# A change to a kernel

A Trainium2 kernel in raw Bass. Each change is traced through the code before it is run; then its result is given, and at the end why.

## The inputs

From the reference program:

~~~python
kernel_name = 'mk_macaron_d2_jaxref_r8_a1fea6'
~~~

The reference program's inputs, by name, type and shape:

~~~text
L0_attn_x: float32 [2, 1024, 128]
L0_attn_Wq: float32 [128, 128]
L0_attn_bq: float32 [128]
L0_attn_Wk: float32 [128, 128]
L0_attn_bk: float32 [128]
L0_attn_Wv: float32 [128, 1024]
L0_attn_bv: float32 [1024]
L0_attn_gamma: float32 [128]
L0_attn_beta: float32 [128]
L0_ffn_W_r: float32 [128, 128]
L0_ffn_W_k: float32 [128, 128]
L0_ffn_W_v: float32 [128, 128]
L0_ffn_mu_r: float32 [128]
L0_ffn_mu_k: float32 [128]
L1_attn_Wq: float32 [128, 128]
L1_attn_Wk: float32 [128, 128]
L1_attn_Wv: float32 [128, 128]
L1_attn_Wbeta: float32 [8, 128]
L1_attn_bbeta: float32 [8]
L1_attn_Walpha: float32 [8, 128]
L1_attn_balpha: float32 [8]
L1_attn_Wo: float32 [128, 128]
L1_attn_bo: float32 [128]
L1_ffn_Wr: float32 [128, 16]
L1_ffn_br: float32 [16]
L1_ffn_W1: float32 [16, 128, 128]
L1_ffn_b1: float32 [16, 128]
L1_ffn_g1: float32 [16, 128]
L1_ffn_be1: float32 [16, 128]
L1_ffn_W2: float32 [16, 128, 128]
L1_ffn_b2: float32 [16, 128]
~~~

## The kernel

This version passes the check below. Parts that the changes do not touch are left out, as marked.

~~~python
from contextlib import ExitStack
import concourse.bass as bass
from concourse import mybir
F32 = mybir.dt.float32
BF16 = mybir.dt.bfloat16
I32 = mybir.dt.int32
ACT = mybir.ActivationFunctionType
ALU = mybir.AluOpType
AX = mybir.AxisListType
P = 128
B, S = 2, 1024
NT = B * S // P
TB = NT // B
NH, DK = 8, 16
# ... lines 15 to 41 left out
def build(nc, A):
    with ExitStack() as ctx:
# ... lines 44 to 71 left out
        stat = sb("stat", [P, NT, 6])
# ... lines 73 to 75 left out
        ps = ctx.enter_context(nc.psum_tensor("ps", [P, 8, 512], F32))
# ... lines 77 to 126 left out
        s_b1 = sem("b1_parts_ready")
        s_b1row = sem("b1_rows_loaded")
        s_clean = sem("rows_cleared")
        s_get, s_ge = sem("g1_be1_turned"), sem("g1_be1_in")
        s_wv = sem("wv_loaded")
        s_wvs = sem("summed_wv_ready")
        class Steps:
            def __init__(self, eng, s):
                self.eng, self.s, self.n = eng, s, 0
            def mark(self, ins):
                ins.then_inc(self.s, 1)
                self.n += 1
                return self.n
            def step(self, ins):
                self.eng.wait_ge(self.s, self.mark(ins))
            def advance(self, chain):
                if chain.last:
                    self.eng.wait_ge(self.s, chain.last)
                chain.last = next(chain.steps, None)
                return chain.last is None
# ... lines 147 to 152 stand in the diff
        def keep_clock(pe, bank, n):
            for _ in range(n):
                pe.matmul(ps[:, bank, :], zerob[:, 0:P], zerob[:, :], start=True, stop=True)
        def bc(ap, shape):
            return ap.to_broadcast(shape)
        class Norm:
            stat = sem("norm_stats")
            xl_v, xl_a = sem("norm_xl_by_vector"), sem("norm_xl_by_scalar")
            tp = sem("norm_turned")
            xt_v, xt_a = sem("norm_xt_by_vector"), sem("norm_xt_by_scalar")
            def __init__(self, first, stride=1):
                self.first, self.stride = first, stride
            def before(self, half):
                return self.first + self.stride * half
        rstd = small[:, 0, 0:NT]
        nmr = small[:, 1, 0:NT]
        mean = small[:, 2, 0:NT]
        def rsqrt(vs, out, v, n, at=12, ti=0):
            y, t, hv = small[:, at, 0:n], small[:, at + 1, 0:n], small[:, at + 2, 0:n]
            yield vs.mark(nc.vector.tensor_scalar(smalli[:, ti, 0:n], v.bitcast(I32), 1, None, ALU.logical_shift_right))
# ... lines 173 to 179 left out
        def norm_vector_stats(dve, vs, n, half, double):
            lo, hi = TB * half, TB * (half + 1)
            for t in range(lo, hi):
                ins = nc.vector.bn_stats(stat[:, t, :], x[:, t, :])
                if t % 2 and t < hi - 1:
                    yield 0
            yield vs.mark(ins)
            me, mo = stat[:, lo:hi, 1], stat[:, lo:hi, 4]
            ve, vo = stat[:, lo:hi, 2], stat[:, lo:hi, 5]
            d, d2, v, v4 = (small[:, i, 0:TB] for i in (4, 5, 6, 7))
            nc.vector.tensor_tensor(d, me, mo, ALU.subtract)
            nc.vector.tensor_tensor(v, ve, vo, ALU.add)
            yield vs.mark(nc.vector.tensor_tensor(mean[:, lo:hi], me, mo, ALU.add))
            nc.vector.tensor_scalar(mean[:, lo:hi], mean[:, lo:hi], 0.5, None, ALU.mult)
            yield vs.mark(nc.vector.tensor_tensor(d2, d, d, ALU.mult))
            yield vs.mark(nc.vector.scalar_tensor_tensor(out=v4, in0=v, scalar=4.0 / P, in1=d2, op0=ALU.mult, op1=ALU.add))
            yield vs.mark(nc.vector.tensor_scalar(v, v4, 0.25, EPS, ALU.mult, ALU.add))
            r = rstd[:, lo:hi]
            yield from rsqrt(vs, r, v, TB)
            if double:
                u, r2 = small[:, 8, 0:TB], small[:, 9, 0:TB]
                yield vs.mark(nc.vector.tensor_tensor(d2, r, r, ALU.mult))
                yield vs.mark(nc.vector.scalar_tensor_tensor(out=u, in0=v4, scalar=0.25, in1=d2, op0=ALU.mult, op1=ALU.mult))
                yield vs.mark(nc.vector.tensor_scalar(u, u, EPS, None, ALU.add))
                yield from rsqrt(vs, r2, u, TB)
                yield vs.mark(nc.vector.tensor_tensor(r, r, r2, ALU.mult))
            nc.vector.scalar_tensor_tensor(out=nmr[:, lo:hi], in0=mean[:, lo:hi], scalar=-1.0, in1=r,
                                           op0=ALU.mult, op1=ALU.mult).then_inc(n.stat, 1)
            for t in range(lo, hi, 2):
                ins = nc.vector.tensor_scalar(xl[:, t, :], x[:, t, :], mean[:, t:t + 1], rstd[:, t:t + 1],
                                              ALU.subtract, ALU.mult)
                if t < hi - 2:
                    yield 0
            ins.then_inc(n.xl_v, 1)
        def norm_scalar_apply(act, n, half):
            act.wait_ge(n.stat, n.before(half) + 1)
# ... lines 216 to 219 left out
        def norm_tensor(pe, n, half):
            pe.wait_ge(n.xl_v, n.before(half) + 1)
            pe.wait_ge(n.xl_a, n.before(half) + 1)
            for g in range(2):
                if n.before(half):
                    pe.wait_ge(n.xt_a if g == 0 else n.xt_v, n.before(half))
                for j in range(4):
                    ins = pe.transpose(ps[:, 6 + g, j * P:(j + 1) * P], xl[:, TB * half + 4 * g + j, :], cc("ident"))
                ins.then_inc(n.tp, 1)
        def xt_out(half, g, permuted):
            if permuted:
                v = xt[:, half, PAD:PAD + S].rearrange("c (j r) -> c j r", j=8)[:, :, 64 * g:64 * g + 64]
                return v
            return xt[:, half, PAD + 512 * g:PAD + 512 * (g + 1)]
        def norm_xt_in(g, permuted):
            if permuted:
                return ps[:, 6 + g, :].rearrange("c (r j) -> c j r", j=8)
            return ps[:, 6 + g, :]
        def norm_scalar_xt(act, n, half, permuted=False, affine=False):
            act.wait_ge(n.tp, 2 * n.before(half) + 1)
            if affine:
                ins = nc.scalar.activation(xt_out(half, 0, permuted), norm_xt_in(0, permuted), ACT.Identity,
                                           bias=wc("beta"), scale=wc("gamma"))
# ... lines 243 to 248 stand in the diff
                ins = nc.vector.tensor_scalar(xt_out(half, 1, permuted), norm_xt_in(1, permuted), wc("gamma"),
                                              wc("beta"), ALU.mult, ALU.add)
            else:
                ins = nc.vector.tensor_copy(xt_out(half, 1, permuted), norm_xt_in(1, permuted))
            ins.then_inc(n.xt_v, 1)
        class Ffn:
            def __init__(self, f, places, k_banks, r_banks, v_banks):
                self.signals(f)
                self.banks = {"k": k_banks, "r": r_banks, "v": v_banks}
                self.xd, self.xr, self.xk = ([arena_f(places[b][i], S) for b in range(B)] for i in range(3))
                self.relu_, self.ka_, self.gate_, self.t_ = (
                    [arena_f(places[q // 2][i] + 512 * (q % 2), 512) for q in range(2 * B)] for i in range(3, 7))
            def bank(self, name, q):
                return ps[:, self.banks[name][q % 2], :]
            def signals(self, f):
                self.mixed = sem(f"f{f}_mixed")
                self.k, self.r, self.v = sem(f"f{f}_k"), sem(f"f{f}_r"), sem(f"f{f}_v")
                self.relu, self.ka = sem(f"f{f}_relu"), sem(f"f{f}_relu_squared")
                self.rs = sem(f"f{f}_gate")
                self.done = sem(f"f{f}_gated")
        def ffn_vector_mix(dve, vs, n, f, half):
            dve.wait_ge(n.xt_a, n.before(half) + 1)
            dve.wait_ge(n.xt_v, n.before(half) + 1)
# ... lines 272 to 371 left out
        turn_at = {o: i for i, (kind, o, k) in enumerate(ring) if kind == "turn"}
        last_mp = {o: i for i, (kind, o, k) in enumerate(ring) if kind == "mp" and k == 31}
# ... lines 374 to 381 left out
        def att_tensor_project(pe, n, half):
            pe.wait_ge(n.xt_a, n.before(half) + 1)
            pe.wait_ge(n.xt_v, n.before(half) + 1)
            if half == 0:
                pe.wait_ge(s_wvs, 2)
            for i, name in enumerate(("att_q", "att_k")):
# ... lines 388 to 399 left out
        def att_scalar_project(act, half, between=None):
            for i in range(2):
                u = 2 * half + i
                if i and between:
                    between()
# ... lines 405 to 410 left out
                nc.scalar.activation(a_parts[:, half, 3 * i, :], a_f[:, :], ACT.Copy).then_inc(a.p1, 1)
                act.wait_ge(a.r1, u + 1)
                nc.scalar.activation(a_parts[:, half, 3 * i + 1, :], a_r[:, :], ACT.Copy).then_inc(a.p2, 1)
        def att_vector_project(dve, half, between=None):
            for i in range(2):
                u = 2 * half + i
                if i and between:
                    between()
# ... lines 419 to 433 left out
        def att_sync_stack(sp, b, store, quads):
            def to_dram(i):
                for k, made in enumerate((a.p1, a.p2, a.p3)):
# ... lines 437 to 461 left out
        def att_tensor(pe, between):
            class done:
                ring = 0
            def ring_units(upto):
                while done.ring < upto:
# ... lines 467 to 514 left out
            for step in range(NSC // 4):
# ... lines 516 to 523 left out
                between(pe, step)
            values(NSC // 4 - 1)
            turn_out(NO - 1)
        def att_vector(dve, vs, between, in_last_octet):
# ... lines 528 to 534 left out
            def ring_units(upto):
                while done.ring < upto:
# ... lines 537 to 555 left out
                    between(dve, u)
# ... lines 557 to 585 left out
        def att_scalar(act, between):
            for i in range(2 * B):
                act.wait_ge(a.stored[i], 48)
            for n in range(NSC):
                o, step = n // 32, n // 4
                between(act, n)
                if n % 64 == 38:
# ... lines 593 to 595 left out
                    nc.scalar.activation(a_ot[:, 0:512], ps[:, 4, :], ACT.Copy).then_inc(a.ot_a, 1)
# ... lines 597 to 600 left out
            between(act, NSC)
# ... lines 602 to 613 left out
        def att_pool_set(pool):
# ... lines 615 to 620 left out
            pool.wait_ge(n1.stat, n1.before(1) + 1)
            nc.gpsimd.memset(a_ks[96:99, 1, :, :], 1.0).then_inc(a.onesk, 1)
        NTL = 2 * S // P + NE - 1
        NGR = (NTL + 3) // 4
        LEAD = 3
# ... lines 626 to 638 left out
        r_ohb = route_f(1324, 64).bitcast(BF16)
        r_e = [route_f(1388 + 32 * b, 4, TB) for b in range(B)]
        r_slot = [route_f(1452 + 16 * b, 2 * TB).bitcast(I32) for b in range(B)]
        r_tab = [route_f(1484 + 32 * b, 32).bitcast(I32) for b in range(B)]
        r_sel = [route_f(1548 + 64 * b, 2, 32) for b in range(B)]
        r_slotf = route_f(1676, 2 * TB)
        r_end = arena_f(19520, 32, NE)
        r_bias = arena_b(20032, 2, 3, P)
        r_tix = [route_f(1692 + b, 1).bitcast(I32) for b in range(B)]
        r_te = route_f(1694, NE)
        r_tc = route_f(1710, 1)
        t_xg = arena_f(0, B, NGR, 4, P)
        t_y = arena_f(8192, 4, 4, P)
        t_yg = arena_f(10240, B, 2, TB, P)
        t_xt = arena_f(14336, 2, 512)
        t_z = arena_f(15360, 4, 4, P)
        t_a = arena_f(17408, 2, 512)
        t_sq = arena_f(18432, 2, 4, P)
        t_ss = arena_f(19456, 2, 8)
        t_rs = arena_f(19472, 2, 8)
# ... lines 659 to 665 stand in the diff
            base, slot, tab = sem("e_bases"), sem("e_slots"), sem("e_tile_table")
            turned, pick = sem("e_bases_turned"), sem("e_tile_one_hot")
            tix = sem("e_tile_experts")
            got, rows_got = [sem(f"e_bias_rows{b}") for b in range(B)], [sem(f"e_bias_rows_in{b}") for b in range(B)]
            gs, gsel = sem("e_scales_summed"), sem("e_scales_in")
            rows_sent = [sem(f"e_rows_sent{b}") for b in range(B)]
            added = sem("e_x_added")
            def __init__(self, i, b, n):
                self.i, self.b, self.n = i, b, n
                self.sent, self.bias, self.brow = self.rows_sent[b], self.got[b], self.rows_got[b]
                self.turn = i // B + 1
                self.all_sent = 16 * 2 * TB * (i // B + 1)
        class t:
            xg = [sem(f"t_rows_loaded{g}") for g in range(NGR)]
            xt, xtc = sem("t_rows_turned"), sem("t_rows_in")
            h, sq, sqr = sem("t_hidden"), sem("t_squared"), sem("t_squares_summed")
            z, zt, ac = sem("t_normed"), sem("t_normed_turned"), sem("t_gelu")
            y, yc = sem("t_out"), sem("t_out_copied")
            ys = [sem(f"t_out_stored{k}") for k in range(4)]
            yg = [sem(f"t_out_gathered{k}") for k in range(4)]
        def tiles_in(g):
            return min(4, NTL - 4 * (g % NGR))
        def moe_tensor_logits(pe, m):
            n, b = m.n, m.b
            pe.wait_ge(n.xt_a, n.before(b) + 1)
            pe.wait_ge(n.xt_v, n.before(b) + 1)
            for k in range(TB):
                ins = pe.matmul(ps[:, LOGIT_BANKS[b], k * NE:(k + 1) * NE], xt[:, b, PAD + k * P:PAD + (k + 1) * P],
                                wc("router"), start=True, stop=True)
            ins.then_inc(m.logits, 1)
        def moe_tensor_count(pe, m):
            bank = COUNT_BANKS[m.b]
# ... lines 698 to 701 left out
        def moe_tensor_turn_bases(pe, m):
            bank = COUNT_BANKS[m.b]
            pe.wait_ge(m.base, m.i + 1)
            pe.transpose(ps[0:NE, bank, 2 * P:3 * P], r_base[:, 0:NE], cc("ident"))
            pe.transpose(ps[0:NE, bank, 3 * P:4 * P], r_base[:, 1:1 + NE], cc("ident")).then_inc(m.turned, 1)
        def moe_tensor_scales(pe, m):
            bank = LOGIT_BANKS[m.b]
            pe.wait_ge(m.pick, m.i + 1)
            pe.wait_ge(s_ge, 1)
            for k in range(2):
                ins = pe.matmul(ps[:, bank, 256 + 32 * k:288 + 32 * k], ge[:, k, :], r_hot[0:NE, 0, :],
                                start=True, stop=True)
            ins.then_inc(m.gs, 1)
        def moe_vector_gap(dve, vs, m):
            b = m.b
            lg, hit, l2 = r_lg, r_t, r_l2
            m1, m2, d, r = (r_e[b][:, i, :] for i in range(4))
            full = [P, TB, NE]
            dve.wait_ge(m.logits, m.i + 1)
            yield vs.mark(nc.vector.tensor_tensor(lg, ps[:, LOGIT_BANKS[b], 0:TB * NE].rearrange("p (t e) -> p t e", e=NE),
                                                  bc(rc("br").unsqueeze(1), full), ALU.add))
            rank = bc(cc("rank").unsqueeze(1), full)
            src = lg
            for mx, oh in ((m1, r_oh[b][:, 0]), (m2, r_oh[b][:, 1])):
                yield vs.mark(nc.vector.tensor_reduce(mx, src, AX.X, ALU.max))
                yield vs.mark(nc.vector.tensor_tensor(hit, src, bc(mx.unsqueeze(2), full), ALU.is_equal))
                yield vs.mark(nc.vector.tensor_tensor(hit, hit, rank, ALU.mult))
                yield vs.mark(nc.vector.tensor_reduce(r, hit, AX.X, ALU.max))
                yield vs.mark(nc.vector.tensor_tensor(oh, hit, bc(r.unsqueeze(2), full), ALU.is_equal))
                if src is lg:
                    yield vs.mark(nc.vector.scalar_tensor_tensor(out=l2, in0=oh, scalar=-3.0e38, in1=lg, op0=ALU.mult,
                                                                 op1=ALU.add))
                src = l2
            nc.vector.tensor_tensor(d, m1, m2, ALU.subtract).then_inc(m.gap, 1)
            nc.vector.tensor_tensor(r_ohb.rearrange("p (e t) -> p t e", e=NE), r_oh[b][:, 0], r_oh[b][:, 1],
                                    ALU.add).then_inc(m.hot, 1)
        def moe_vector_slots(dve, vs, m):
            b = m.b
            bank = COUNT_BANKS[b]
            ends, before = r_run[:, 15:8 + P:8], r_run[:, 7:P:8]
# ... lines 742 to 744 left out
            yield vs.mark(nc.vector.scalar_tensor_tensor(out=r_n, in0=ends, scalar=P - 1.0, in1=before, op0=ALU.add,
# ... lines 746 to 748 left out
            yield vs.mark(nc.vector.scalar_tensor_tensor(out=r_off, in0=r_base[:, 0:NE], scalar=-1.0, in1=before,
# ... lines 750 to 782 left out
        def moe_scalar_scales(act, m):
            act.wait_ge(m.gs, m.i + 1)
            nc.scalar.activation(r_sel[m.b].rearrange("p a b -> p (a b)"), ps[:, LOGIT_BANKS[m.b], 256:320], ACT.Copy)\
                .then_inc(m.gsel, 1)
        def moe_pool_send(pool, m):
            n, b = m.n, m.b
            pool.wait_ge(n.xl_a, n.before(b) + 1)
            pool.wait_ge(n.xl_v, n.before(b) + 1)
# ... lines 791 to 821 left out
            b, u = m.b, NGR * m.i + g
            if g == 0:
                sp.wait_ge(m.sent, m.all_sent)
            if u >= NGR:
                sp.wait_ge(t.xt, u - NGR + 1)
            k = tiles_in(g)
            sp.dma_start(t_xg[:, b, g, 0:k, :],
                         rows_in[b].rearrange("(j p) c -> p j c", p=P)[:, 4 * g:4 * g + k, :]).then_inc(t.xg[g], 16)
        def moe_sync_bias(sp, m):
            sp.wait_ge(m.bias, 16 * m.turn)
            for i in range(3):
                sp.dma_start(brow[8 * i:8 * i + 8, m.b, :, :, :], r_bias[0:32, :, i, :]).then_inc(m.brow, 16)
        def moe_scalar_store(act, m, g):
            b, u = m.b, NGR * m.i + g
            act.wait_ge(t.yc, u + 1)
            k = tiles_in(g)
            act.dma_start(rows_out[b].rearrange("(j p) c -> p j c", p=P)[:, 4 * g:4 * g + k, :],
                          t_y[:, u % 4, 0:k, :]).then_inc(t.ys[u % 4], 16)
        def moe_sync(sp, pair):
            for m in pair:
# ... lines 842 to 848 stand in the diff
            def turn_in(u):
                m, g = pair[(u - u0) // NGR], (u - u0) % NGR
                pe.wait_ge(t.xg[g], 16 * (m.i + 1))
                if u >= u0 + 2:
                    pe.wait_ge(t.xtc, u - 1)
                for j in range(tiles_in(g)):
                    ins = pe.transpose(ps[:, TURN_IN_BANKS[u % 2], j * P:(j + 1) * P], t_xg[:, m.b, g, j, :], cc("ident"))
                ins.then_inc(t.xt, 1)
            def hidden(u):
                m, g = pair[(u - u0) // NGR], (u - u0) % NGR
                k = tiles_in(g)
                if g == 0:
                    pe.wait_ge(m.tab, m.i + 1)
                    pe.wait_ge(m.brow, 48 * m.turn)
                regs = [pe.alloc_register(f"e{u}_{j}") for j in range(4)]
                pe.load(regs, r_tab[m.b][0:1, 4 * g:4 * g + 4])
                at = [pe.snap(r, min_val=0, max_val=(NE - 1) * P) for r in regs]
                where[u] = regs, at
                pe.wait_ge(t.xtc, u + 1)
                if u >= u0 + 4:
                    pe.wait_ge(t.z, u - 3)
                bank = HIDDEN_BANKS[u % 4]
                pe.matmul(ps[:, bank, :], pick[:, g, :], brow[:, m.b, :, 0, :], start=True, stop=False)
                for j in range(k):
                    ins = pe.matmul(ps[:, bank, j * P:(j + 1) * P], t_xt[:, u % 2, j * P:(j + 1) * P],
                                    w1[:, :, :].rearrange("c e f -> c (e f)")[:, bass.ds(at[j], P)], start=False, stop=(j == k - 1))
                ins.then_inc(t.h, 1)
            def turn(u):
                g = (u - u0) % NGR
                pe.wait_ge(t.z, u + 1)
                for j in range(tiles_in(g)):
                    ins = pe.transpose(ps[:, TURN_BANK, j * P:(j + 1) * P], t_z[:, u % 4, j, :], cc("ident"))
                ins.then_inc(t.zt, 1)
            def out(u):
                m, g = pair[(u - u0) // NGR], (u - u0) % NGR
                k = tiles_in(g)
                pe.wait_ge(t.ac, u + 1)
                if u >= u0 + 1:
                    pe.wait_ge(t.yc, u)
                regs, at = where.pop(u)
                pe.matmul(ps[:, OUT_BANK, :], pick[:, g, :], brow[:, m.b, :, 1, :], start=True, stop=False)
                for j in range(k):
                    ins = pe.matmul(ps[:, OUT_BANK, j * P:(j + 1) * P], t_a[:, u % 2, j * P:(j + 1) * P],
                                    w2[:, :, :].rearrange("c e f -> c (e f)")[:, bass.ds(at[j], P)], start=False, stop=(j == k - 1))
# ... lines 893 to 906 stand in the diff
                    turn_in(u + LEAD + 1)
# ... lines 908 to 914 stand in the diff
                k = tiles_in(u)
                act.wait_ge(t.xt, u + 1)
                if u >= u0 + 2:
                    act.wait_ge(t.h, u - 1)
                nc.scalar.activation(t_xt[:, u % 2, 0:P * k], ps[:, TURN_IN_BANKS[u % 2], 0:P * k], ACT.Copy).then_inc(t.xtc, 1)
            def squares(u):
                k = tiles_in(u)
                act.wait_ge(t.h, u + 1)
                if u >= u0 + 2:
                    act.wait_ge(t.sqr, u - 1)
                nc.scalar.activation(t_sq[:, u % 2, 0:k, :], ps[:, HIDDEN_BANKS[u % 4], 0:P * k].rearrange("p (j f) -> p j f", f=P),
                                     ACT.Square).then_inc(t.sq, 1)
            def gelu(u):
                m, g = pair[(u - u0) // NGR], (u - u0) % NGR
                act.wait_ge(t.zt, u + 1)
                if u >= u0 + 2:
                    act.wait_ge(t.y, u - 1)
                for j in range(tiles_in(g)):
                    k = 4 * g + j
                    ins = nc.scalar.activation(t_a[:, u % 2, j * P:(j + 1) * P], ps[:, TURN_BANK, j * P:(j + 1) * P], ACT.Gelu,
                                               bias=r_sel[m.b][:, 1, k:k + 1], scale=r_sel[m.b][:, 0, k:k + 1])
                ins.then_inc(t.ac, 1)
            def out_in(u):
                k = tiles_in(u)
                act.wait_ge(t.y, u + 1)
                if u >= 4:
                    act.wait_ge(t.ys[u % 4], 16 * (u // 4))
                nc.scalar.activation(t_y[:, u % 4, 0:k, :], ps[:, OUT_BANK, 0:P * k].rearrange("p (j f) -> p j f", f=P), ACT.Copy)\
                    .then_inc(t.yc, 1)
            for u in range(u0, u0 + LEAD + 1):
# ... lines 945 to 950 stand in the diff
                gelu(u)
                if u > u0:
                    store(u - 1)
                if u + LEAD + 1 < last:
                    rows(u + LEAD + 1)
                if u + LEAD < last:
                    squares(u + LEAD)
                out_in(u)
            store(last - 1)
        def moe_vector_tiles(dve, vs, pair, behind):
            u0 = NGR * pair[0].i
            def summed(u):
                k = tiles_in(u)
                dve.wait_ge(t.sq, u + 1)
                nc.vector.tensor_reduce(t_ss[:, u // 2 % 2, 4 * (u % 2):4 * (u % 2) + k], t_sq[:, u % 2, 0:k, :], AX.X, ALU.add)\
                    .then_inc(t.sqr, 1)
            def rstds(u):
                k = 4 + tiles_in(u)
                v = t_ss[:, u // 2 % 2, 0:k]
                yield vs.mark(nc.vector.tensor_scalar(v, v, 1.0 / P, EPS, ALU.mult, ALU.add))
                yield from rsqrt(vs, t_rs[:, u // 2 % 2, 0:k], v, k, at=16, ti=1)
            def scaled(u):
                k = tiles_in(u)
                if u >= u0 + 4:
# ... lines 975 to 978 left out
            for u in range(u0, u0 + 2 * NGR, 2):
# ... lines 980 to 982 left out
                vs.finish(Chain(rstds(u + 1)))
                scaled(u)
                scaled(u + 1)
                behind(u - u0)
# ... lines 987 to 1019 left out
        l_vp = arena_f(28032, NT, NH, 2 * DK)
# ... lines 1021 to 1023 left out
        class l:
# ... lines 1025 to 1032 left out
            vp, o, oc = sem("l_values_spread"), sem("l_out"), sem("l_out_in")
            done, y, bo = sem("l_projected"), sem("l_x_added"), sem("l_bias_added")
        def lin_tensor(pe, n):
# ... lines 1036 to 1042 left out
            for b in range(B):
                if b:
                    keep_clock(pe, 5, 16)
                    norm_tensor(pe, n, 1)
                pe.wait_ge(n.xt_a, n.before(b) + 1)
                pe.wait_ge(n.xt_v, n.before(b) + 1)
# ... lines 1049 to 1088 left out
            keep_clock(pe, 4, 12)
            pe.wait_ge(l.te, 2)
            pe.wait_ge(l.ktc, 2)
            pe.wait_ge(l.vp, 3)
# ... lines 1093 to 1102 left out
            def values(t):
# ... lines 1104 to 1112 left out
                for par in range(2):
                    for i in range(4):
                        ins = pe.matmul(ps[32 * i:32 * i + 32, 4 + g % 2, at:at + P], l_vp[:, t, 2 * i + par, :],
# ... lines 1116 to 1140 left out
        def lin_scalar(act, n, after):
            def product_in(t):
                act.wait_ge(l.g, t + 1)
                nc.scalar.activation(l_g[:, t, :], ps[:, t % 4, 0:3 * P], ACT.Copy).then_inc(l.g_in, 1)
# ... lines 1145 to 1147 left out
            norm_scalar_xt(act, n, 1)
# ... lines 1149 to 1164 left out
            act.wait_ge(l.vp, 1)
            for par in range(2):
                nc.scalar.activation(
                    l_vp.rearrange("p t (i two) d -> p t i two d", two=2)[:, :, :, par, DK * par:DK * par + DK],
                    l_g[:, :, 2 * P:3 * P].rearrange("p t (i two d) -> p t i two d", two=2, d=DK)[:, :, :, par, :],
                    ACT.Copy).then_inc(l.vp, 1)
            def q_in(g):
                act.wait_ge(l.qt, g + 1)
                for m in range(4):
                    nc.scalar.activation(l_qm[:, m, 512 * g:512 * (g + 1)], ps[:, 2 + g % 2, :], ACT.Copy,
                                         scale=cc("quarter")[:, m:m + 1]).then_inc(l.qm, 1)
                nc.scalar.activation(l_qt[:, 512 * g:512 * (g + 1)], ps[:, 2 + g % 2, :], ACT.Copy).then_inc(l.qm, 1)
            def k_in(g):
                act.wait_ge(l.kt, g + 1)
                act.wait_ge(l.kv, g + 1)
                nc.scalar.activation(l_kt[:, 512 * g:512 * (g + 1)], ps[:, 6 + g % 2, :], ACT.Copy).then_inc(l.ktc, 1)
# ... lines 1181 to 1191 left out
            for g in range(4):
# ... lines 1193 to 1195 left out
                nc.scalar.activation(l_ot[:, 4 * g:4 * g + 4, :].rearrange("p a b -> p (a b)"), ps[:, 4 + g % 2, :],
                                     ACT.Copy).then_inc(l.oc, 1)
        def lin_rope(eng, src, t4, b, after, each=False):
# ... lines 1199 to 1211 left out
        def lin_vector(dve, vs, n, after):
# ... lines 1213 to 1215 left out
            vs.finish(Chain(norm_vector_stats(dve, vs, n, 1, False)))
            product_in(1)
            product_in(3)
            norm_vector_xt(dve, n, 1)
# ... lines 1220 to 1267 left out
            for t in range(NT):
                if t == 4:
                    states(1)
                for k in range(2):
# ... lines 1272 to 1277 left out
                    if t >= 11:
                        for _ in range(3):
                            vs.advance(stats)
                if t == 8:
                    lin_vector_add(dve, 0)
                if t == 10:
                    lin_vector_add(dve, 1)
                    dve.wait_ge(l.y, 2)
                    stats = Chain(norm_vector_stats(dve, vs, after, 0, False))
            vs.finish(stats)
# ... lines 1288 to 1295 left out
        def lin_pool(pool, n):
            pool.wait_ge(n.xl_a, n.before(1) + 1)
            pool.wait_ge(n.xl_v, n.before(1) + 1)
# ... lines 1299 to 1318 left out
        n2, f2 = Norm(4, 2), Ffn(2, [places((0, 4), (8192, 3)), places((20480, 7))], (6, 7), (6, 7), (6, 7))
        n3 = Norm(5, 2)
        n4 = Norm(8)
        n5 = Norm(10)
        m3 = [Moe(b, b, n3) for b in range(B)]
        m5 = [Moe(2 + b, b, n5) for b in range(B)]
        block = ctx.enter_context(nc.Block())
        @block.sync
        def _(sp):
# ... lines 1328 to 1352 left out
            for i, parts in enumerate((b1p, b2p)):
                sp.dma_start(bias_parts[:, i], parts[:, :, :]).then_inc(s_b1row, 16)
            moe_sync(sp, m3)
            moe_sync(sp, m5)
            out_view = A["out"].rearrange("(t p) d -> p t d", p=P)
            for q in range(8):
                sp.wait_ge(Moe.added, 4 * B + q + 1)
                sp.dma_start(out_view[:, 2 * q:2 * q + 2, :], x[:, 2 * q:2 * q + 2, :]).then_inc(s_out, 16)
            sp.wait_ge(s_out, 128)
        @block.gpsimd
        def _(pool):
            nc.gpsimd.memset(xt[:, :, 0:PAD], 0.0).then_inc(s_set, 1)
            nc.gpsimd.memset(zerob[:, :], 0.0).then_inc(s_set, 1)
            pool.wait_ge(s_w, 48)
            nc.gpsimd.tensor_copy(pick[:, :, :], bc(cc("pick")[0:24].unsqueeze(2), [24, 8, P])).then_inc(s_set, 1)
            nc.gpsimd.tensor_copy(identb[:, :], cc("ident")).then_inc(s_set, 1)
            nc.gpsimd.tensor_copy(onesb[:, :], cc("ones")).then_inc(s_set, 1)
            nc.gpsimd.tensor_scalar(laterb[:, :], cc("causal"), -1.0, None, ALU.add).then_inc(s_set, 1)
            nc.gpsimd.memset(r_run[:, 0:8], 0.0).then_inc(s_set, 1)
            nc.gpsimd.memset(r_base[:, 0:1], 0.0).then_inc(s_set, 1)
# ... lines 1373 to 1382 stand in the diff
            moe_pool_send(pool, m5[0])
            moe_pool_send(pool, m5[1])
            moe_pool_fetch(pool, m5[0])
            moe_pool_fetch(pool, m5[1])
        def tensor_in_attention(pe, step):
            if step == 53:
                pe.wait_ge(a.mpu, len(ring))
                norm_tensor(pe, n2, 0)
            if step == 56:
                ffn_tensor_k(pe, f2, 0)
            if step == 58:
                ffn_tensor_r(pe, f2, 0)
            if step == 60:
                ffn_tensor_v(pe, f2, 0)
        def scalar_in_attention(act, p):
            if p == 198:
                norm_scalar_apply(act, n2, 0)
            if p == 214:
                norm_scalar_xt(act, n2, 0)
            if p == 230:
# ... lines 1403 to 1405 left out
            if p == NSC:
                norm_scalar_apply(act, n3, 0)
        def vector_between(vs):
            stats = Chain(norm_vector_stats(nc.vector, vs, n2, 0, False))
            first = ring_upto(32 * 4 + 12)
            def between(dve, u):
                if first <= u:
                    vs.advance(stats)
                if u == len(ring) - 1:
                    vs.finish(stats)
            return between
        def vector_in_last_octet(dve, vs, add):
            norm_vector_xt(dve, n2, 0)
            ffn_vector_mix(dve, vs, n2, f2, 0)
# ... lines 1420 to 1422 left out
            vs.finish(Chain(norm_vector_stats(dve, vs, n3, 0, False)))
# ... lines 1424 to 1441 left out
        def _(dve):
            vs = Steps(dve, s_v)
            for half in range(2):
                dve.wait_ge(s_x[half], 32)
                vs.finish(Chain(norm_vector_stats(dve, vs, n0, half, False)))
            dve.wait_ge(s_set, 4)
            dve.wait_ge(s_w, 48)
            for half in range(2):
                norm_vector_xt(dve, n0, half)
                ffn_vector_mix(dve, vs, n0, f0, half)
            dve.wait_ge(s_wv, 16)
            nc.vector.tensor_reduce(wvs[:, :], arena_f(28672, P, 8), AX.X, ALU.add).then_inc(s_wvs, 1)
            nc.vector.tensor_reduce(bvs[:, :], rc("bv").rearrange("p (a b) -> p a b", b=8), AX.X, ALU.add)\
                .then_inc(s_wvs, 1)
            ffn_vector_add(dve, vs, f0, 0)
            vs.finish(Chain(norm_vector_stats(dve, vs, n1, 0, True)))
            ffn_vector_add(dve, vs, f0, 1)
            dve.wait_ge(s_get, 1)
            nc.vector.tensor_copy(ge[:, :, :], ps[0:NE, 1, 0:2 * P].rearrange("p (a b) -> p a b", a=2)).then_inc(s_ge, 1)
            norm_vector_xt(dve, n1, 0, permuted=True, affine=True)
            vs.finish(Chain(norm_vector_stats(dve, vs, n1, 1, True)))
            dve.wait_ge(s_wvs, 2)
            att_vector_project(dve, 0, lambda: norm_vector_xt(dve, n1, 1, permuted=True, affine=True))
# ... lines 1465 to 1479 stand in the diff
                if k == 2 * NGR - 2:
                    moe_vector_add(dve, vs, m3[0])
                    vs.finish(Chain(norm_vector_stats(dve, vs, n4, 0, False)))
            moe_vector_tiles(dve, vs, m3, behind_m3)
            norm_vector_xt(dve, n4, 0)
# ... lines 1485 to 1495 stand in the diff
                if k == 2 * NGR - 2:
                    moe_vector_add(dve, vs, m5[0])
            moe_vector_tiles(dve, vs, m5, behind_m5)
            moe_vector_add(dve, vs, m5[1])
        @block.scalar
        def _(act):
            for half in range(2):
                norm_scalar_apply(act, n0, half)
            act.wait_ge(s_w, 48)
            for half in range(2):
                norm_scalar_xt(act, n0, half)
            ffn_scalar_k(act, f0, 0)
            ffn_scalar_r(act, f0, 0)
            ffn_scalar_k(act, f0, 1)
            ffn_scalar_r(act, f0, 1)
            norm_scalar_apply(act, n1, 0)
            norm_scalar_xt(act, n1, 0, permuted=True, affine=True)
            norm_scalar_apply(act, n1, 1)
# ... lines 1514 to 1542 stand in the diff
            keep_clock(pe, 0, CLOCK_FILL)
            pe.wait_ge(s_w, 48)
            pe.wait_ge(s_set, 4)
            for half in range(2):
                norm_tensor(pe, n0, half)
            for half in range(2):
                ffn_tensor_k(pe, f0, half)
                ffn_tensor_r(pe, f0, half)
                ffn_tensor_v(pe, f0, half)
            keep_clock(pe, 0, CLOCK_FILL)
            pe.wait_ge(f0.relu, 4)
            for i, name in enumerate(("g1", "be1")):
                ins = pe.transpose(ps[0:NE, 1, i * P:(i + 1) * P], wc(name), cc("ident"))
            ins.then_inc(s_get, 1)
            norm_tensor(pe, n1, 0)
            pe.wait_ge(s_ge, 1)
            att_tensor_project(pe, n1, 0)
            norm_tensor(pe, n1, 1)
            pe.wait_ge(a.f32, 1)
            keep_clock(pe, 0, CLOCK_FILL)
            att_tensor_project(pe, n1, 1)
            pe.wait_ge(a.onesk, 4)
            att_tensor(pe, tensor_in_attention)
# ... lines 1566 to 1584 stand in the diff
            keep_clock(pe, 0, 6)
# ... lines 1586 to 1600 stand in the diff
        a, n = CCOLS[name]
        c[:, a:a + n] = v
    i = np.arange(P)
    put("ident", np.eye(P))
    put("causal", (i[:, None] <= i[None, :]))
    put("blocks", (i[:, None] // DK == i[None, :] // DK))
    half = DK // 2
    inv = (np.float32(1.0) / np.power(np.float32(10000.0), np.arange(half, dtype=np.float32) / np.float32(half)))
    ang = np.arange(S, dtype=np.float32)[:, None] * inv.astype(np.float32)[None, :]
    for name, f in (("cos", np.cos), ("sin", np.sin)):
        put(name, f(ang).astype(np.float32).reshape(TB, P, half).transpose(1, 0, 2).reshape(P, TB * half))
    put("rank", NE - np.arange(NE)[None, :])
    put("quarter", (i[:, None] // DK) % 4 == np.arange(4)[None, :])
    put("ones", 1.0)
    put("head", i[:, None] // DK == np.arange(NH)[None, :])
    put("tiles", P * np.arange(32)[None, :])
    put("tile", P * i[:, None])
    put("pick", i[:, None] % 8 == np.arange(8)[None, :])
    return c
def kernel(**inputs):
# ... lines 1621 to 1643 left out
~~~

## The check

Each version is built for the chip and then run in the instruction-level simulator with its race detector on. The run must end, and the outputs must be finite and agree with the reference within bounds. A version can fail by a data race, a semaphore race, a deadlock, NaN or inf, wrong values, a read of memory that it has not written, or a refusal by the build. The simulator fills memory that was never written with NaN and refuses most reads of bytes that still belong to an earlier tile. The race detector takes semaphore waits and drains, with what follows from them, as order. Queue order serves between TensorE's matmuls and transposes, except in the row-tile case below; on another engine it does not order a compute instruction's write after an earlier compute instruction's read, whatever the distance. It also counts as data races, when nothing orders them, two engines on one PSUM bank and 32-partition quadrant, reads included; two matmuls from different row tiles of one tiling mode into one bank and quadrant; and two Pool instructions in which different Q7 cores both read or both write the same 16 partitions, the cores being counted from each operand's start partition. A wait on an engine's compute instruction covers its earlier compute instructions. Most reads of SBUF or PSUM bytes last written under another tensor's name are refused, padding included.

## Change 1, to the kernel above

~~~diff
--- before.py
+++ after.py
@@ -147,6 +147,11 @@
             def finish(self, chain):
                 while not self.advance(chain):
                     pass
+            def finish_both(self, one, other):
+                ended = [False, False]
+                while not all(ended):
+                    for i, chain in enumerate((one, other)):
+                        ended[i] = ended[i] or self.advance(chain)
         class Chain:
             def __init__(self, steps):
                 self.steps, self.last = steps, 0
@@ -243,6 +248,10 @@
             else:
                 ins = nc.scalar.activation(xt_out(half, 0, permuted), norm_xt_in(0, permuted), ACT.Copy)
             ins.then_inc(n.xt_a, 1)
+        def norm_scalar_xt_both(act, n, half):
+            norm_scalar_xt(act, n, half)
+            act.wait_ge(n.tp, 2 * n.before(half) + 2)
+            nc.scalar.activation(xt_out(half, 1, False), norm_xt_in(1, False), ACT.Copy).then_inc(n.xt_v, 1)
         def norm_vector_xt(dve, n, half, permuted=False, affine=False):
             dve.wait_ge(n.tp, 2 * n.before(half) + 2)
             if affine:
@@ -659,7 +668,8 @@
         TURN_IN_BANKS = (0, 1)
         HIDDEN_BANKS = (2, 3, 4, 5)
         TURN_BANK, OUT_BANK = 6, 7
-        LOGIT_BANKS, COUNT_BANKS = (0, 4), (1, 5)
+        LOGIT_BANKS, COUNT_BANKS = (0, 6), (1, 7)
+        FILL_BANK = 2
         class Moe:
             logits, gap, gate = sem("e_logits"), sem("e_logit_gap"), sem("e_gate")
             hot, count = sem("e_one_hot"), sem("e_counts")
@@ -842,7 +852,7 @@
                 moe_sync_bias(sp, m)
                 for g in range(NGR):
                     moe_sync_load(sp, m, g)
-        def moe_tensor(pe, pair):
+        def moe_tensor(pe, pair, between):
             u0 = NGR * pair[0].i
             last = u0 + 2 * NGR
             where = {}
@@ -893,14 +903,17 @@
                 ins.then_inc(t.y, 1)
                 for r in regs:
                     pe.free_register(r)
-            for m in pair:
+            def routed(m):
                 pe.wait_ge(m.slot, m.i + 1)
                 pe.wait_ge(m.pick, m.i + 1)
                 pe.wait_ge(m.gsel, m.i + 1)
-            for u in range(u0, u0 + LEAD + 1):
-                turn_in(u)
-                if u < u0 + LEAD:
-                    hidden(u)
+            routed(pair[0])
+            turn_in(u0)
+            for u in range(u0, u0 + LEAD):
+                turn_in(u + 1)
+                hidden(u)
+                between(u - u0)
+            routed(pair[1])
             for u in range(u0, last):
                 turn(u)
                 if u + LEAD + 1 < last:
@@ -908,7 +921,7 @@
                 if u + LEAD < last:
                     hidden(u + LEAD)
                 out(u)
-        def moe_scalar(act, pair):
+        def moe_scalar(act, pair, between):
             u0 = NGR * pair[0].i
             last = u0 + 2 * NGR
             def rows(u):
@@ -945,6 +958,7 @@
                 rows(u)
                 if u < u0 + LEAD:
                     squares(u)
+            between()
             def store(u):
                 moe_scalar_store(act, pair[(u - u0) // NGR], (u - u0) % NGR)
             for u in range(u0, last):
@@ -1373,10 +1387,9 @@
             pool.wait_ge(s_set, 8)
             att_pool_set(pool)
             att_pool_negmax(pool, Steps(pool, s_p))
-            pool.wait_ge(n2.stat, n2.before(1) + 1)
-            nc.gpsimd.memset(l_vp[:, :, :, :], 0.0).then_inc(l.vp, 1)
             moe_pool_send(pool, m3[0])
             moe_pool_send(pool, m3[1])
+            nc.gpsimd.memset(l_vp[:, :, :, :], 0.0).then_inc(l.vp, 1)
             moe_pool_fetch(pool, m3[0])
             moe_pool_fetch(pool, m3[1])
             lin_pool(pool, n4)
@@ -1465,15 +1478,14 @@
             att_vector_project(dve, 1)
             att_vector(dve, vs, vector_between(vs), vector_in_last_octet)
             dve.wait_ge(s_set, 8)
-            norm_vector_xt(dve, n3, 0)
-            vs.finish(Chain(norm_vector_stats(dve, vs, n2, 1, False)))
-            vs.finish(Chain(moe_vector_gap(dve, vs, m3[0])))
-            norm_vector_xt(dve, n2, 1)
+            norms = Chain(norm_vector_stats(dve, vs, n2, 1, False))
+            for _ in range(16):
+                vs.advance(norms)
+            vs.finish_both(norms, Chain(moe_vector_gap(dve, vs, m3[0])))
             ffn_vector_mix(dve, vs, n2, f2, 1)
             vs.finish(Chain(moe_vector_slots(dve, vs, m3[0])))
             ffn_vector_add(dve, vs, f2, 1)
             vs.finish(Chain(norm_vector_stats(dve, vs, n3, 1, False)))
-            norm_vector_xt(dve, n3, 1)
             vs.finish(Chain(moe_vector_gap(dve, vs, m3[1])))
             vs.finish(Chain(moe_vector_slots(dve, vs, m3[1])))
             def behind_m3(k):
@@ -1485,11 +1497,11 @@
             moe_vector_add(dve, vs, m3[1])
             lin_vector(dve, vs, n4, n5)
             dve.wait_ge(l.y, 4)
-            norm_vector_xt(dve, n5, 0)
-            vs.finish(Chain(moe_vector_gap(dve, vs, m5[0])))
-            vs.finish(Chain(norm_vector_stats(dve, vs, n5, 1, False)))
+            norms = Chain(norm_vector_stats(dve, vs, n5, 1, False))
+            for _ in range(10):
+                vs.advance(norms)
+            vs.finish_both(norms, Chain(moe_vector_gap(dve, vs, m5[0])))
             vs.finish(Chain(moe_vector_slots(dve, vs, m5[0])))
-            norm_vector_xt(dve, n5, 1)
             vs.finish(Chain(moe_vector_gap(dve, vs, m5[1])))
             vs.finish(Chain(moe_vector_slots(dve, vs, m5[1])))
             def behind_m5(k):
@@ -1514,29 +1526,28 @@
             att_scalar_project(act, 0, lambda: norm_scalar_xt(act, n1, 1, permuted=True, affine=True))
             att_scalar_project(act, 1)
             att_scalar(act, scalar_in_attention)
-            norm_scalar_xt(act, n3, 0)
+            norm_scalar_xt_both(act, n3, 0)
             norm_scalar_apply(act, n2, 1)
+            norm_scalar_xt_both(act, n2, 1)
             moe_scalar_gate(act, m3[0])
-            norm_scalar_xt(act, n2, 1)
             ffn_scalar_k(act, f2, 1)
             ffn_scalar_r(act, f2, 1)
             norm_scalar_apply(act, n3, 1)
-            norm_scalar_xt(act, n3, 1)
+            norm_scalar_xt_both(act, n3, 1)
             moe_scalar_scales(act, m3[0])
             moe_scalar_gate(act, m3[1])
-            moe_scalar_scales(act, m3[1])
-            moe_scalar(act, m3)
+            moe_scalar(act, m3, lambda: moe_scalar_scales(act, m3[1]))
             norm_scalar_apply(act, n4, 0)
             norm_scalar_xt(act, n4, 0)
             lin_scalar(act, n4, n5)
-            norm_scalar_xt(act, n5, 0)
+            norm_scalar_xt_both(act, n5, 0)
             moe_scalar_gate(act, m5[0])
             norm_scalar_apply(act, n5, 1)
-            norm_scalar_xt(act, n5, 1)
+            norm_scalar_xt_both(act, n5, 1)
             moe_scalar_scales(act, m5[0])
             moe_scalar_gate(act, m5[1])
             moe_scalar_scales(act, m5[1])
-            moe_scalar(act, m5)
+            moe_scalar(act, m5, lambda: None)
         @block.tensor
         def _(pe):
             pe.wait_ge(s_set, 2)
@@ -1566,19 +1577,27 @@
             norm_tensor(pe, n3, 0)
             pe.wait_ge(a.done, NO)
             moe_tensor_logits(pe, m3[0])
+            keep_clock(pe, FILL_BANK, 6)
             norm_tensor(pe, n2, 1)
             moe_tensor_count(pe, m3[0])
+            keep_clock(pe, FILL_BANK, 10)
             ffn_tensor_k(pe, f2, 1)
             ffn_tensor_r(pe, f2, 1)
             ffn_tensor_v(pe, f2, 1)
             moe_tensor_turn_bases(pe, m3[0])
+            keep_clock(pe, FILL_BANK, 26)
             norm_tensor(pe, n3, 1)
             moe_tensor_scales(pe, m3[0])
             moe_tensor_logits(pe, m3[1])
+            keep_clock(pe, FILL_BANK, 12)
             moe_tensor_count(pe, m3[1])
-            moe_tensor_turn_bases(pe, m3[1])
-            moe_tensor_scales(pe, m3[1])
-            moe_tensor(pe, m3)
+            keep_clock(pe, FILL_BANK, 16)
+            def between_m3(k):
+                if k == 0:
+                    moe_tensor_turn_bases(pe, m3[1])
+                if k == 2:
+                    moe_tensor_scales(pe, m3[1])
+            moe_tensor(pe, m3, between_m3)
             pe.wait_ge(t.yc, 2 * NGR)
             norm_tensor(pe, n4, 0)
             lin_tensor(pe, n4)
@@ -1586,15 +1605,17 @@
             pe.wait_ge(l.y, 4)
             norm_tensor(pe, n5, 0)
             moe_tensor_logits(pe, m5[0])
+            keep_clock(pe, FILL_BANK, 12)
             moe_tensor_count(pe, m5[0])
             norm_tensor(pe, n5, 1)
             moe_tensor_turn_bases(pe, m5[0])
+            moe_tensor_logits(pe, m5[1])
             moe_tensor_scales(pe, m5[0])
-            moe_tensor_logits(pe, m5[1])
             moe_tensor_count(pe, m5[1])
             moe_tensor_turn_bases(pe, m5[1])
             moe_tensor_scales(pe, m5[1])
-            moe_tensor(pe, m5)
+            keep_clock(pe, FILL_BANK, 36)
+            moe_tensor(pe, m5, lambda k: None)
 def shape_constants(np):
     c = np.zeros((P, CTOTAL), np.float32)
     def put(name, v):
~~~

### Trace

1. Hunks in order.
- `finish_both`: alternates two DVE chains over `s_v`.
- `norm_scalar_xt_both`: ACT also copies bank 7 to the upper 512 columns of `xt` and increments `n.xt_v`.
- `LOGIT_BANKS`/`COUNT_BANKS` become (0,6) and (1,7); `FILL_BANK` is 2.
- `moe_tensor`: `routed` is split per m, `turn_in` runs one ahead, and `between` is added.
- `moe_scalar`: `between()` follows the opening loop.
- Pool: the `l_vp` memset moves after both sends and its `n2.stat` wait goes.
- DVE: four `norm_vector_xt` calls go (n3 and n5, both halves) and also that of n2 half 1; norm and gap chains interleave.
- ACT: matching `norm_scalar_xt_both` calls; `moe_scalar_scales(m3[1])` moves.
- PE: fills on bank 2; `m3[1]` bases and scales move into the tiles; `m5[1]` logits precede `m5[0]` scales.

2. Semaphore `xt_v`: can a wait be met by different engines' increments? Indices are n2 = 4,6; n3 = 5,7; n4 = 8,9; n5 = 10,11. ACT makes the sixth (n3 half 0) after `act.wait_ge(n.tp, 2 * n.before(half) + 2)`, tp 12. Before that transpose group PE executed `pe.wait_ge(n.xt_a if g == 0 else n.xt_v, n.before(half))`, xt_v 5, which is DVE's increment for n2 half 0. The handover back is alike: DVE's ninth waits tp 18, and PE had waited xt_v 8. ACT's eleventh follows ten. Every increment follows the previous one, so this closes.

3. The new ACT copy writes `xt[:, half, PAD+512:...]` from one bank to SBUF, legal for ACT. Could an earlier reader of that half still be active? n3 half 0 replaces n2 half 0, read by DVE's `ffn_vector_mix(f2,0)`. The tp wait reaches `xl_v` 6, a DVE increment after that mix. n3 half 1 replaces n2 half 1 likewise, through `xl_v` 8. n2 half 1 replaces data that PE projected from earlier on its own queue. Consumers wait both `xt_a` and `xt_v`. Closed.

4. DVE loses tp waits. Does it overwrite `xl` under a PE transpose? n3 half 1 writes `xl` tiles 8 to 15, read by the n2 half 1 transposes. `ffn_vector_mix` waits `xt_a` and `xt_v` 7 first, and ACT made that `xt_v` after tp 14. After n3 half 1 the gap waits `m.logits`, later on PE than the transposes. The n5 half 1 write follows n4's own `norm_vector_xt`, kept in `lin_vector`. Closed.

5. Chain interleaving. Norm steps use `small` rows 0 to 2, 4 to 7 and 12 up; the gap uses `r_lg`, `r_t`, `r_l2`, `r_e`, `r_oh`. Sixteen advances on n2 half 1: three yields of 0 (t = 9, 11, 13), the marked stats, mean, d2, v4, v, then rsqrt. Each advance first waits `chain.last`, so a dependent step still waits its own producer even with the other chain's mark between. If the chain ended early, `next(..., None)` repeats None harmlessly. Does bn_stats on x half 1 now lack a wait after attention's addition? The removed tp 12 wait reached DVE at least as far as `xl_v` 6. Attention's additions to x do not rest on it: each is a `vs.step`, so DVE waits for it on `s_v`. For n5, `dve.wait_ge(l.y, 4)` remains. Closed.

6. Bank 6 for `m3[1]`: the n3 half 1 transposes fill 6 and 7 and ACT reads both. `moe_tensor_logits` waits `xt_a` and `xt_v` 8, then writes bank 6; the count in bank 7 follows. DVE reads both. Scales at k = 2 rewrite bank 6 columns 256 to 319 after `m.pick` 2, which follows the gap's reads. ACT reads them and increments `gsel`. Only after `routed(pair[1])` do `turn(u0)` (bank 6) and `out(u0)` (bank 7) write. FFN f2 half 1 in 6 and 7 is over, since n3 stats need its result and PE waited `xl_v` 8. The PSUM rule of the Trainium skill, guarding by bank and quadrant, is met. For m5 the logits wait `xt` 12 before bank 6.

7. Banks 0 to 5 in the early tiles. `turn_in(u0)` and `turn_in(u0+1)` write 0 and 1, used by `m3[0]`; `routed(pair[0])` waits slot, pick and gsel 1. Hidden u0 to u0+2 write 2, 3, 4, none of which `m3[1]` now uses. First fill of bank 2 follows logits: `xt_a` and `xt_v` 6 cover ACT's attention reads, and `a.done` NO with `xl_v` 6 bounds DVE's; the lines assigning attention's remaining banks are left out. Before the m5 fill, `l.y` 4 and ACT's xt increments cover `q_in` and the products. The fill is written only by PE and nothing reads it.

8. Deadlock in the new opening of tiles? k = 0: `turn_in(0)`, `turn_in(1)`, `hidden(0)` need `m3[0]` rows, tab, brow and xtc 1. ACT has rows(0) first; it needs only xt 1. Then `turn_bases(m3[1])` needs base 2 from DVE, which does not depend on tiles. k = 1: `turn_in(2)` needs xtc 1, `hidden(1)` xtc 2. k = 2: `turn_in(3)` needs xtc 2, `hidden(2)` xtc 3; ACT's rows(2) needs h 1. Scales then need pick 2, given after turned. ACT's squares(2) needs sqr 1, which DVE gives once slots of `m3[1]` end; turned was issued at k = 0. rows(3) needs xt 4 and h 2. Then `between()` gets gs 2, and `routed(pair[1])` gets gsel 2. No cycle here.

9. Does `brow` of `m3[0]` hang on Pool's send of `m3[1]`, which might need turned of `m3[1]`? The gather lines are left out. If the bias gather sat in `moe_pool_fetch` with the output gathers, the bias of `m3[1]` would come after outputs of `m3[0]`, while `hidden(8)` precedes `out(5)`: the passing code would hang. That points to the bias belonging to the send, so `m3[0]`'s bias is issued before the send of `m3[1]`. A residual doubt, leaning closed.

10. `r_hot` is shared: `m3[0]` scales read it before PE's `turn_bases(m3[1])`; for m5, `scales(m5[0])` precedes `count(m5[1])`. If DVE rewrites it only after turned, both hold; the write is in left-out lines, and in m3 the scales also precede the count.

11. Pool memset of `l_vp`: floats 28032 to 32127. f2 ends at 20480 + 7168 = 27648, and tile buffers and `r_bias` lie lower. `moe_pool_send(m3[1])` waits `xl_a` and `xl_v` 8, later on DVE than the dropped `n2.stat` 7. ACT's `act.wait_ge(l.vp, 1)` still orders its writes after the clear. Closed.

12. Other ACT and PE order: the m5 logits move needs xt 12, which ACT makes before `scales(m5[0])`; `gate(m5[0])` needs only the gap. Early m3: DVE's gap needs logits 1, reached through ACT's n3 half 0 copies, which need no later DVE work.

13. No fault follows from the printed lines. The riskiest new access is PE's tile work in banks 6 and 7 over routing data of `m3[1]`, closed by `routed(pair[1])` waiting `gsel`. The leading doubt is a deadlock through left-out Pool waits. The forecast is a pass.

Verdict before the run: it passes the check (chance of passing: 82 in 100).

### Result

The version passed the check. It also gave the right result on a Trainium2 chip.

## Why change 1 passed

A near version failed with a data race:

~~~text
PsumBankConflict: PSUM bank conflict (core 0): PE WRITE(ps) and the earlier Activation READ(ps) both use PSUM bank 0, partitions 0-31, and nothing orders them: the earlier instruction is Activation instruction #341 and engine PE is only synchronized with Activation instructions through #340.
Prior Instruction I-4325 : ACT Activation wait:S[e_scales_summed]>=1 out=[dt.float32@route_set+1548:[[1712, 128], [1, 64]]] in=[dt.float32@ps_set+256:[[4096, 128], [1, 64]], 0, 1, 0] func=ActivationFunctionType.Copy  update:S[e_scales_in]++1
[cut]
~~~

From that version to this one:

~~~diff
--- before.py
+++ after.py
@@ -904,4 +904,9 @@
                 for r in regs:
                     pe.free_register(r)
+            def routed(m):
+                pe.wait_ge(m.slot, m.i + 1)
+                pe.wait_ge(m.pick, m.i + 1)
+                pe.wait_ge(m.gsel, m.i + 1)
+            routed(pair[0])
             turn_in(u0)
             for u in range(u0, u0 + LEAD):
@@ -909,8 +914,5 @@
                 hidden(u)
                 between(u - u0)
-            for m in pair:
-                pe.wait_ge(m.slot, m.i + 1)
-                pe.wait_ge(m.pick, m.i + 1)
-                pe.wait_ge(m.gsel, m.i + 1)
+            routed(pair[1])
             for u in range(u0, last):
                 turn(u)
~~~

The easiest place to break is bank 0, shared by two uses. `LOGIT_BANKS` is (0, 6), so `moe_scalar_scales(act, m3[0])` reads `ps[:, LOGIT_BANKS[m.b], 256:320]` from bank 0, while `TURN_IN_BANKS` is (0, 1), so `turn_in(u0)` writes bank 0. The passing version puts `routed(pair[0])` before `turn_in(u0)`. Its `pe.wait_ge(m.gsel, m.i + 1)` waits for 1, the increment made by that very ACT read. `routed(pair[1])` can come later because the second half uses banks 6 and 7.

The near version kept all these waits after the opening loop. Its message names the ACT read at offset 256, waiting on `e_scales_summed` at 1 and incrementing `e_scales_in`: the scales read of `m3[0]`. The PE write is likely a transpose of `turn_in(u0)`; the cut message does not name it.

PE's latest earlier order from ACT fits "through #340": the logits of `m3[1]` wait `xt_a` and `xt_v` at 8, and ACT issues the scales read right after that `xt_v` increment. So #340 is likely that copy. The rule is the check's bank-and-quadrant rule; the PSUM page of the Trainium skill says such a collision also raises an error on the chip.

The trace in hindsight. The forecast was right. Step 7 decided it: `turn_in` writes banks 0 and 1, and `routed(pair[0])` waits gsel 1. The near version lacked exactly that order. Step 13 ranked banks 6 and 7 as riskiest; the printed failure was in bank 0, which step 7 had already closed. Steps 7 (attention's remaining banks), 9 (where Pool gathers the bias rows), 10 (when `r_hot` is rewritten) and 12 (what the gate waits for) rested in part on left-out lines. The pass settles the deadlock doubt of step 9 and the race doubts of 7 and 10 for the check; the chip run gave the right result too.

To carry over. When a joint wait is split so that tile work starts earlier, check for each PSUM bank of that first work that a wait covering the last ACT and DVE accesses of the bank, reads included, still stands ahead of the first PE write.
